# A change to a kernel

A Trainium2 kernel in raw Bass. Each change is traced through the code before it is run; then its result is given, and at the end why.

## The inputs

From the reference program:

~~~python
kernel_name = 'mk_xattn_ffn_d2_seqx_r4_2d5f15'
~~~

The reference program's inputs, by name, type and shape:

~~~text
x: float32 [8, 112, 1024]
ctx_4096: float32 [8, 375, 1024]
mask_BxSxS2_ff0: float32 [8, 112, 375]
L0_xattn_Wq: float32 [1024, 1024]
L0_xattn_bq: float32 [1024]
L0_xattn_Wk: float32 [1024, 1024]
L0_xattn_bk: float32 [1024]
L0_ffn_A: float32 [4, 16, 1024]
L0_ffn_B: float32 [4, 1024, 16]
L0_ffn_Wr: float32 [4, 1024]
L1_xattn_wq: float32 [1024, 4096]
L1_xattn_wk: float32 [1024, 1024]
L1_xattn_wv: float32 [1024, 1024]
L1_xattn_wo: float32 [4096, 1024]
L1_ffn_route_w: float32 [8, 1024]
L1_ffn_A: float32 [8, 16, 1024]
L1_ffn_Bw: float32 [8, 1024, 16]
~~~

## The kernel

This version passes the check below. Parts that the changes do not touch are left out, as marked.

~~~python
from contextlib import ExitStack
import concourse.bass as bass
from concourse import mybir
F32 = mybir.dt.float32
F32R = mybir.dt.float32r
ALU = mybir.AluOpType
ACT = mybir.ActivationFunctionType
AX = mybir.AxisListType.X
P = 128
BATCH, SEQ, DIM = 8, 112, 1024
KEYS = 375
KEYS_EVEN = 376
KEY_TILES, KEY_TILE = 3, 125
CH = DIM // P
TOK = BATCH * SEQ
HALF = TOK // 2
QUAD = HALF // SEQ
GROUPS, PER_GROUP = 8, 4
HEADS = GROUPS * PER_GROUP
L0_EXPERTS, L0_TOP = 4, 2
L1_EXPERTS, L1_TOP = 8, 1
RANK = 16
# ... lines 23 to 29 left out
def f32(ap):
    return ap.bitcast(F32)
def take_waits(eng, passed):
    eng.sem_inc(passed, 1)
# ... lines 34 to 37 left out
        self.normed = sem(f"{name}_normed")
        self.turned = sem(f"{name}_turned")
# ... lines 40 to 76 left out
        self.turned = sem(f"{name}_mturned")
# ... lines 78 to 100 left out
    first = e * RANK
# ... lines 102 to 140 left out
        last = pe.matmul(mid[:, 0:width], xnt[:, c, :], aw[:, c, :], start=(c == 0), stop=(c == CH - 1))
# ... lines 142 to 151 left out
def split_product(pe, out, stationary, moving, first, last):
    for i, (a, b) in enumerate(PASSES):
        mm = pe.matmul(out, stationary[a], moving[b], start=(first and i == 0),
                       stop=(last and i == 2))
# ... lines 156 to 164 stand in the diff
            return ctx.enter_context(nc.sbuf_tensor(name, shape, dt))
        def sem(name, ctx=outer):
            return ctx.enter_context(nc.semaphore(name))
        banks = [outer.enter_context(nc.psum_tensor(f"bank{i}", [P, 512], F32)) for i in range(8)]
# ... lines 169 to 174 left out
        k.kt_dram, k.v_dram, k.q_dram, k.x2_dram = kt_dram, v_dram, q_dram, x2_dram
        k.banks, k.passed = banks, sem("passed")
        k.ident, k.minus_half = sb("ident", [P, P]), sb("minus_half", [SEQ, 1])
        with ExitStack() as heads, ExitStack() as layer0:
            k.qp = sb("qp_then_xn3", [P, CH, TOK], ctx=layer0)
            k.qb = sb("q_dot_bk", [1, TOK], ctx=layer0)
            share_operands(nc, k, layer0)
            query_phase(nc, k)
# ... lines 183 to 190 stand in the diff
            query1_phase(nc, k, first)
            layer0.close()
            attention_phase(nc, k, first)
def share_operands(nc, k, ctx):
    sb, pair, sem = buffers_of(nc, ctx)
    both = pair("shared_operand", [P, CH * TOK])
    slot, half = CH * KEYS_EVEN, CH * HALF
# ... lines 198 to 200 left out
    k.qp_split = [x[:, slot:slot + CH * SEQ].rearrange("p (c t) -> p c t", c=CH) for x in both]
    k.qb_split = [x[0:1, slot + CH * SEQ:slot + (CH + 1) * SEQ] for x in both]
    k.xn3 = [[x[:, h * half:(h + 1) * half].rearrange("p (c t) -> p c t", c=CH) for h in range(2)] for x in both]
    k.raw = sb("raw_weights_then_ctx_rows", [P, KEY_TILES, DIM])
    k.w_first = pair("w_first", [P, 2, DIM])
    k.c_raw = sb("ctx_raw", [P, 2, 2, KEYS_EVEN])
def weight_tile(k, n):
    return [x[:, n] for x in k.w_first] if n < 2 else [x[:, n - 2] for x in k.w_rest]
# ... lines 209 to 213 left out
def buffers_of(nc, ctx, side="left"):
    def sb(name, shape, dt=F32):
        return ctx.enter_context(nc.sbuf_tensor(name, shape, dt, side=side))
    def pair(name, shape):
        return [ctx.enter_context(nc.sbuf_tensor(f"{name}_{p}", shape, F32R, side=side)) for p in ("high", "low")]
    def sem(name):
        return ctx.enter_context(nc.semaphore(name))
# ... lines 221 to 223 left out
        sb, pair, sem = buffers_of(nc, ctx)
        bank = k.banks
# ... lines 226 to 228 left out
        xn, raw = k.xn1, k.raw
# ... lines 230 to 238 left out
        w_in = [sem(f"b_w_in{i}") for i in range(2)]
        w_high = sem("b_w_high")
        w_low = sem("b_w_low")
        acc = sem("b_acc")
        q_high = sem("b_q_high")
# ... lines 244 to 247 left out
        c_in = [sem(f"b_c_in{i}") for i in range(2)]
        c_high, c_low = sem("b_c_high"), sem("b_c_low")
        FIRST = ((0, 0), (1, 0), (0, 1), (1, 1))
# ... lines 251 to 284 left out
            def weight_high(i, slot, used):
                act.wait_ge(w_in[slot], 16 * i + 16)
                act.wait_ge(acc, used)
                act.activation(k.w_first[0][:, slot], raw[:, slot], ACT.Copy).then_inc(w_high, 1)
# ... lines 289 to 338 left out
            def weight_low(i, slot):
                pool.wait_ge(w_high, 2 * i + slot + 1)
                pool.tensor_tensor(k.w_first[1][:, slot], raw[:, slot], f32(k.w_first[0][:, slot]),
                                   ALU.subtract).then_inc(w_low, 1)
# ... lines 343 to 364 left out
            def rows_low(n):
                for j in range(2):
                    dve.wait_ge(s1.evacuated, 2 * n + j + 1)
                    at = slice(SEQ * n, SEQ * (n + 1))
                    dve.tensor_tensor(xn[1][:, 4 * j:4 * j + 4, at],
                                      bank[4 + 2 * (n % 2) + j][:, 0:HALF].rearrange("p (c t) -> p c t", c=4),
                                      f32(xn[0][:, 4 * j:4 * j + 4, at]), ALU.subtract).then_inc(xn_low, 1)
# ... lines 372 to 452 left out
def key_phase(nc, k):
    with ExitStack() as ctx:
        sb, pair, sem = buffers_of(nc, ctx)
# ... lines 456 to 462 stand in the diff
        w_low = sem("k_w_low")
        c_in = [sem(f"k_c_in{i}") for i in range(2)]
        c_high = sem("k_c_high")
        c_low = sem("k_c_low")
        q_high = sem("k_q_high")
        q_low = sem("k_q_low")
# ... lines 469 to 480 stand in the diff
                for j in js:
                    sp.wait_ge(c_low, pairs * (b - 1) + j + 1)
# ... lines 483 to 492 stand in the diff
                sp.dma_start(k.raw[:, c % 3], k.wv1[:, c, :]).then_inc(w_in[c % 3], 16)
            with sp.Fori(0, GROUPS // 2 - 1) as i:
                for t in range(2):
                    sp.wait_ge(w_low, 2 * i + t + 2)
# ... lines 497 to 525 stand in the diff
                    act.wait_ge(w_in[t], 16 * i + 16)
# ... lines 527 to 547 stand in the diff
            with pool.Fori(0, GROUPS // 2 - 1) as i:
                for t in range(2):
# ... lines 550 to 562 stand in the diff
            dve.sem_inc(ready, 2)
# ... lines 564 to 581 stand in the diff
            def batch(b, t):
                for g in range(GROUPS):
                    pe.wait_ge(read, GROUPS * b + g + 1)
                    if g >= 1:
                        pe.wait_ge(w_low, g + 2)
                    for c in range(CH):
                        if g == 0 and c % 2 == 0 and not (known(b) and b == 0):
                            pe.wait_ge(c_low, pairs * (b - 1) + c // 2 + 3)
                        mm = split_product(pe, bank[g][:, 0:KEYS_EVEN],
                                           [p[:, c * P:(c + 1) * P] for p in weight_tile(k, g)],
                                           [p[t][:, c, :] for p in k.ctx_ring], c == 0, c == CH - 1)
                    mm.then_inc(acc, 1)
# ... lines 594 to 598 left out
def rotate(dve, product, cos, sin, straight, crossed):
    half = P // 2
    dve.tensor_tensor(straight, product, cos, ALU.mult)
    dve.tensor_tensor(crossed[0:half], product[half:P], sin[half:P], ALU.mult)
    return dve.tensor_tensor(crossed[half:P], product[0:half], sin[0:half], ALU.mult)
def layer0_phase(nc, k):
    with ExitStack() as ctx:
        sb, pair, sem = buffers_of(nc, ctx)
        bank = k.banks
        score_bank, turn_bank, v_bank, row_banks, xn_banks = bank[0], bank[1], bank[2:4], bank[4:6], bank[6:8]
        width = L0_EXPERTS * RANK + L0_EXPERTS
        ct, cn, qp = k.ctx_ring, k.raw, k.qp_split
        wv = [weight_tile(k, c) for c in range(CH)]
        xr = sb("c_x_rows", [SEQ, 2, DIM])
        qb = k.qb_split
        ones = sb("ones_row", [1, KEYS_EVEN], F32R)
# ... lines 615 to 621 stand in the diff
        aw, bw = sb("a0_sb", [P, CH, width]), sb("b0_sb", [L0_EXPERTS * RANK, DIM])
        tri = sb("tri0_sb", [SEQ, L0_EXPERTS, L0_EXPERTS])
        consts, ones_set = sem("c_consts"), sem("c_ones_set")
        c_in = [sem(f"c_c_in{i}") for i in range(2)]
        c_high, c_low = sem("c_c_high"), sem("c_c_low")
        cn_in, x_in = sem("c_cn_in"), [sem(f"c_x_in{i}") for i in range(2)]
        x_out = [sem(f"c_x_out{i}") for i in range(2)]
        q_high, q_low = sem("c_q_high"), sem("c_q_low")
# ... lines 630 to 636 stand in the diff
        x_high, x_low = sem("c_x_high"), sem("c_x_low")
        tile_used = sem("c_tile_used")
        w_in = sem("c_w_in")
# ... lines 640 to 645 stand in the diff
                batch(i, 1, True)
            batch(BATCH // 2 - 1, 0, True)
            batch(BATCH // 2 - 1, 1, False)
        @block.sync
        def _(sp):
            def load_ctx(b):
                for j in range(pairs):
                    sp.wait_ge(c_low, pairs * b + j + 1)
                    sp.dma_start(k.c_raw[:, j % 2], k.ctx_t[b, :, 2 * j:2 * j + 2, :]).then_inc(c_in[j % 2], 16)
# ... lines 655 to 664 left out
            sp.wait_ge(w_low, 1)
            load_cn(0)
# ... lines 667 to 676 stand in the diff
                for p in range(3):
# ... lines 678 to 685 left out
                sp.wait_ge(sl.added, 2 * b + 2)
# ... lines 687 to 694 stand in the diff
        @block.scalar
# ... lines 696 to 702 stand in the diff
                    split_ctx_high(act, k, j, slot, c_high)
            def next_x_high(js):
# ... lines 705 to 707 left out
            def query_high(b):
                act.activation(qp[0], k.qp[:, :, bass.ds(SEQ * b, SEQ)], ACT.Copy).then_inc(q_high, 1)
                act.activation(qb[0], k.qb[:, bass.ds(SEQ * b, SEQ)], ACT.Copy).then_inc(q_high, 1)
# ... lines 711 to 716 stand in the diff
                b = 2 * i + t
# ... lines 718 to 724 stand in the diff
                if ahead:
# ... lines 726 to 765 left out
        def _(pool):
            pool.sem_inc(c_low, pairs + 2)
            pool.sem_inc(q_low, 1)
            def ctx_low(b, slot):
                for j in range(pairs):
                    pool.wait_ge(c_high, pairs * b + j + 1)
                    split_ctx_low(pool, k, j, slot, c_low)
# ... lines 773 to 785 left out
            def batch(i, t, ahead):
                b = 2 * i + t
                if ahead:
                    query_low(b + 1)
                    ctx_low(b + 1, 1 - t)
                norm_rstd(pool, sn, ln, 2 * b, 0, k.minus_half[:, :])
                if not ahead:
                    for j in range(pairs):
                        at = slice(2 * j, 2 * j + 2)
                        pool.wait_ge(x_high, j + 1)
                        pool.tensor_tensor(k.xn3[1][0][:, at, :], k.qp[:, at, 0:HALF], f32(k.xn3[0][0][:, at, :]),
                                           ALU.subtract).then_inc(x_low, 1)
                    pool.wait_ge(w_high, 2)
                    pool.tensor_tensor(k.w_first[1][:, 0], k.raw[:, 0], f32(k.w_first[0][:, 0]),
                                       ALU.subtract).then_inc(w_low, 1)
                norm_rstd(pool, sn, ln, 2 * b + 1, 0, k.minus_half[:, :])
            batches(pool, batch)
        @block.vector
# ... lines 804 to 812 stand in the diff
                dve.wait_ge(exped, b + 1)
# ... lines 814 to 819 stand in the diff
                    dve.scalar_tensor_tensor(out=xr[:, t, cols], in0=row_banks[h][0:SEQ, :], scalar=inv[:, 0:1],
                                             in1=xr[:, t, cols], op0=ALU.mult,
                                             op1=ALU.add).then_inc(attn_added, 1)
# ... lines 823 to 830 stand in the diff
                    dve.tensor_tensor(xr[:, t, cols], row_banks[h][0:SEQ, :], xr[:, t, cols],
                                      ALU.add).then_inc(sl.added, 1)
# ... lines 833 to 838 stand in the diff
            def batch(i, t, ahead):
# ... lines 840 to 846 stand in the diff
                        if beside and c == CH - 2:
# ... lines 848 to 892 left out
def query1_phase(nc, k, first):
    with ExitStack() as ctx:
        sb, pair, sem = buffers_of(nc, ctx)
        bank = k.banks[4:8]
# ... lines 897 to 903 stand in the diff
        w_high, w_low = sem("d_w_high"), sem("d_w_low")
# ... lines 905 to 913 stand in the diff
            with eng.Fori(1, LAST) as i:
# ... lines 915 to 917 left out
            for n, other in enumerate(beside):
                if other:
                    other()
                if n < 4:
                    half_tile(4 * LAST + n, LAST, n // 2, n % 2)
        @block.sync
# ... lines 924 to 932 stand in the diff
            load_w(0, 0)
# ... lines 934 to 936 left out
            def head_pair(i, more):
                for t in range(2):
                    if more:
                        load_w(i, t)
                    for h in range(2):
                        store(4 * i + 2 * t + h, i, t, h)
            with sp.Fori(1, LAST - 1) as i:
                head_pair(i, True)
            for s in stored:
# ... lines 946 to 952 stand in the diff
            for s in w_in:
                act.sem_inc(s, 16)
            act.sem_inc(w_high, 1)
            act.activation(k.w_first[0][:, 1], k.raw[:, 1], ACT.Copy).then_inc(w_high, 1)
            for j in range(CH // 2):
                at = slice(2 * j, 2 * j + 2)
                act.activation(k.xn3[0][1][:, at, :], k.qp[:, at, HALF:TOK], ACT.Copy).then_inc(x_high, 1)
            def weight_high(i, t, used):
# ... lines 961 to 984 stand in the diff
            dve.sem_inc(ready, 2)
            for s in stored:
                dve.sem_inc(s, 16)
            for j in range(CH // 2):
                at = slice(2 * j, 2 * j + 2)
                dve.wait_ge(x_high, j + 1)
                dve.tensor_tensor(k.xn3[1][1][:, at, :], k.qp[:, at, HALF:TOK], f32(k.xn3[0][1][:, at, :]),
# ... lines 992 to 999 stand in the diff
                dve.wait_ge(ready, unit + 1)
# ... lines 1001 to 1008 stand in the diff
                lambda: first.mask_scores(dve, 0, 0, (0, 1)),
                lambda: first.mask_scores(dve, 0, 0, (2, 3)),
# ... lines 1011 to 1027 left out
def known(s):
    return isinstance(s, int)
def half_of(s, u):
    return s // 2 if known(s) else (s - u % 2) // 2
class AttentionSteps:
    def __init__(self, nc, ctx, k):
        sb, pair, sem = buffers_of(nc, ctx, "right")
# ... lines 1035 to 1056 stand in the diff
        self.turned = sem("e_turned")
# ... lines 1058 to 1100 stand in the diff
            split_product(pe, self.s_bank[h % 2][0:SEQ, 0:KEYS_EVEN], [x[:, t, h, :] for x in self.q],
                          [x[:, t, :] for x in self.kt], True, True).then_inc(self.scored, 1)
# ... lines 1103 to 1115 left out
    def exps(self, act, s, u, heads):
        t = u % 2
        for h in heads:
            act.wait_ge(self.negated, 4 * s + h + 1)
            act.activation(self.s_buf[:, t, h, :], self.s_buf[:, t, h, :], ACT.Exp, bias=self.nm[:, t, h:h + 1],
                           accum_out=self.total[:, t, h:h + 1]).then_inc(self.exped, 1)
    def normalise(self, dve, s, u):
# ... lines 1123 to 1126 left out
        for h in range(PER_GROUP):
            dve.tensor_scalar(self.s_buf[:, t, h, :], self.s_buf[:, t, h, :], self.inv[:, t, h:h + 1], None,
# ... lines 1129 to 1149 stand in the diff
    with ExitStack() as ctx:
        sb, pair, sem = buffers_of(nc, ctx)
        bank = k.banks
        p_bank, o_bank, y_bank = bank[2:5], bank[5], bank[6:8]
        H = PER_GROUP
        STEPS = GROUPS * BATCH
        k.yt = sb("y_t", [P, CH, TOK])
        raw_wo = sb("e_raw_wo", [P, 2, H, 256])
        wo = pair("e_wo", [P, 4, H, 256])
# ... lines 1159 to 1165 stand in the diff
        o_high, o_low = sem("e_o_high"), sem("e_o_low")
        y_acc = sem("e_y_acc")
# ... lines 1168 to 1179 left out
        def _(sp):
            def load_wo(b, g, early):
                if not (early and b < 2):
                    sp.wait_ge(wo_low, 4 * g + b - 1)
# ... lines 1184 to 1192 stand in the diff
            for q_stored in first.q_stored:
                sp.wait_ge(q_stored, 16 + 16 * HEADS // 2)
            steps(sp, step)
        @block.scalar
        def _(act):
# ... lines 1198 to 1205 stand in the diff
                        act.wait_ge(o_acc, s)
                    act.activation(pt[0][:, c, :], p_bank[c][0:KEY_TILE, 0:HALF], ACT.Copy).then_inc(pt_high, 1)
                if more:
# ... lines 1209 to 1215 stand in the diff
                if u < 4:
                    act.wait_ge(wo_in[u % 2], 16 * (2 * g + u // 2) + 16)
                    if not (known(s) and s < 4):
                        act.wait_ge(y_acc, 2 * s - 6)
                    act.activation(wo[0][:, u], raw_wo[:, u % 2], ACT.Copy).then_inc(wo_high, 1)
            steps(act, step)
# ... lines 1222 to 1232 stand in the diff
                                       ALU.subtract).then_inc(wo_low, 1)
                if known(s) and s < 4:
# ... lines 1235 to 1280 left out
        def _(pe):
# ... lines 1282 to 1292 left out
            def step(s, u, g):
# ... lines 1294 to 1308 left out
                    project(s, u, 0)
                if more:
# ... lines 1311 to 1317 stand in the diff
                    pe.wait_ge(pt_low, 3 * s + c + 1)
                    mm = split_product(pe, o_bank[:, 0:HALF], [x[:, t, c, :] for x in v],
# ... lines 1320 to 1328 left out
    bank = k.banks
# ... lines 1330 to 1501 left out
~~~

## The check

Each version is built for the chip and then run in the instruction-level simulator with its race detector on. The run must end, and the outputs must be finite and agree with the reference within bounds. A version can fail by a data race, a semaphore race, a deadlock, NaN or inf, wrong values, a read of memory that it has not written, or a refusal by the build. The simulator fills memory that was never written with NaN and refuses most reads of bytes that still belong to an earlier tile. The race detector takes semaphore waits and drains, with what follows from them, as order. Queue order serves between TensorE's matmuls and transposes, except in the row-tile case below; on another engine it does not order a compute instruction's write after an earlier compute instruction's read, whatever the distance. It also counts as data races, when nothing orders them, two engines on one PSUM bank and 32-partition quadrant, reads included; two matmuls from different row tiles of one tiling mode into one bank and quadrant; and two Pool instructions in which different Q7 cores both read or both write the same 16 partitions, the cores being counted from each operand's start partition. A wait on an engine's compute instruction covers its earlier compute instructions. Most reads of SBUF or PSUM bytes last written under another tensor's name are refused, padding included.

## Change 1, to the kernel above

~~~diff
--- before.py
+++ after.py
@@ -156,9 +156,9 @@
     return mm
 def build(nc, x, ctx_nat, ctx_t, mask, wq0_t, wk0, bq, bk, a0, b0, wq1, wk1, wv1, wo1, a1, b1,
           rope_q, rope_k, ident_in, tri0_in, tri1_in, out):
-    kt_dram = nc.dram_tensor("k_rotated", (BATCH, GROUPS, P, KEYS_EVEN), F32, kind="Internal").ap()
-    v_dram = nc.dram_tensor("v_rows", (BATCH, KEY_TILES, KEY_TILE, DIM), F32, kind="Internal").ap()
-    q_dram = nc.dram_tensor("q_rotated", (HEADS, P, TOK), F32, kind="Internal").ap()
+    kt_dram = nc.dram_tensor("k_rotated", (BATCH, GROUPS, P, 2, KEYS_EVEN), F32, kind="Internal").ap()
+    v_dram = nc.dram_tensor("v_rows", (BATCH, GROUPS, KEY_TILE, KEY_TILES, 2, P), F32, kind="Internal").ap()
+    q_dram = nc.dram_tensor("q_rotated", (HEADS, P, BATCH, 2, SEQ), F32, kind="Internal").ap()
     x2_dram = nc.dram_tensor("x_after_layer0", (BATCH, SEQ, DIM), F32, kind="Internal").ap()
     with ExitStack() as outer:
         def sb(name, shape, dt=F32, ctx=outer):
@@ -183,8 +183,9 @@
             with ExitStack() as context:
                 keep, keep_pair, keep_sem = buffers_of(nc, context)
                 k.w_rest = keep_pair("w_rest", [P, CH - 2, DIM])
-                k.k_rotated = keep("k_rotated_sb", [P, 4, KEYS_EVEN])
-                k.k_stored = [keep_sem(f"k_stored{i}") for i in range(4)]
+                k.parts = keep("k_parts_then_v_rows", [P, 2 * DIM], F32R)
+                k.k_parts = k.parts[:, 0:4 * KEYS_EVEN].rearrange("p (s a k) -> p s a k", s=2, a=2)
+                k.k_stored = [keep_sem(f"k_stored{i}") for i in range(2)]
                 key_phase(nc, k)
                 layer0_phase(nc, k)
             first = AttentionSteps(nc, heads, k)
@@ -456,7 +457,8 @@
         bank = k.banks
         rope = sb("k_rope", [P, 2, KEYS_EVEN])
         straight, crossed = sb("k_straight", [P, 2, KEYS_EVEN]), sb("k_crossed", [P, 2, KEYS_EVEN])
-        rotated, stored = k.k_rotated, k.k_stored
+        rotated = sb("k_rotated_sb", [P, 2, KEYS_EVEN])
+        parts, stored = k.k_parts, k.k_stored
         consts = sem("k_consts")
         w_in = [sem(f"k_w_in{i}") for i in range(3)]
         w_high = sem("k_w_high")
@@ -469,12 +471,16 @@
         acc = sem("k_acc")
         read = sem("k_read")
         ready = sem("k_ready")
+        key_high, key_low = sem("k_key_high"), sem("k_key_low")
         block = ctx.enter_context(nc.Block())
         pairs = CH // 2
-        def two_by_two(eng, batch):
-            with eng.Fori(0, BATCH // 2) as i:
+        LAST = BATCH - 1
+        def batches(eng, batch):
+            with eng.Fori(0, BATCH // 2 - 1) as i:
+                batch(2 * i, 0)
                 batch(2 * i + 1, 1)
-                batch(2 * i + 2, 0)
+            batch(LAST - 1, 0)
+            batch(LAST, 1)
         @block.sync
         def _(sp):
             def load_ctx(b, source, js=range(pairs)):
@@ -483,10 +489,10 @@
                     sp.dma_start(k.c_raw[:, j % 2], k.ctx_t[source, :, 2 * j:2 * j + 2, :]).then_inc(
                         c_in[j % 2], 16)
             def store_head(b, g):
-                sp.wait_ge(ready, GROUPS * b + g + 3)
-                sp.dma_start(k.kt_dram[b, g], rotated[:, g % 4]).then_inc(stored[g % 4], 16)
-            def store(b):
-                for g in range(GROUPS):
+                sp.wait_ge(key_low, GROUPS * b + g + 3)
+                sp.dma_start(k.kt_dram[b, g], f32(parts[:, g % 2])).then_inc(stored[g % 2], 16)
+            def store(b, gs=range(GROUPS)):
+                for g in gs:
                     store_head(b, g)
             def load_wv(c):
                 sp.wait_ge(w_low, GROUPS + 1 if c < 3 else GROUPS + c - 1)
@@ -497,29 +503,35 @@
                     sp.dma_start(k.raw[:, t], k.wk1[2 * i + t + 2].rearrange("p c m -> p (c m)")).then_inc(
                         w_in[t], 16)
             sp.dma_start(rope[:, :, :], k.rope_k).then_inc(consts, 16)
+            def batch(b, source):
+                load_ctx(b + 1, source, (0, 1))
+                store(b, (0,))
+                load_ctx(b + 1, source, (2, 3))
+                store(b, range(1, GROUPS))
             with sp.Fori(0, BATCH // 2 - 1) as i:
-                load_ctx(2 * i + 1, 2 * i + 1)
-                store(2 * i)
-                load_ctx(2 * i + 2, 2 * i + 2)
-                store(2 * i + 1)
-            load_ctx(BATCH - 1, BATCH - 1)
+                batch(2 * i, 2 * i + 1)
+                batch(2 * i + 1, 2 * i + 2)
+            batch(LAST - 1, LAST)
             load_ctx(BATCH, 0, (0, 1))
             for c in range(3):
                 load_wv(c)
-            store(BATCH - 2)
+            store(LAST, (0,))
             load_ctx(BATCH, 0, (2, 3))
-            for g in range(GROUPS):
-                store_head(BATCH - 1, g)
-                if g + 3 < CH:
-                    load_wv(g + 3)
+            for g in range(1, GROUPS):
+                store_head(LAST, g)
+                if 3 <= g + 2 < CH:
+                    load_wv(g + 2)
             sp.wait_ge(w_in[1], 16 * (GROUPS // 2 - 1 + 3))
         @block.scalar
         def _(act):
-            def ctx_high(b, slot):
-                act.wait_ge(acc, GROUPS * b + GROUPS)
-                for j in range(pairs):
-                    act.wait_ge(c_in[j % 2], 16 * (2 * (b - 1) + j // 2) + 16)
+            def ctx_high(b, slot, js):
+                for j in js:
+                    act.wait_ge(c_in[j % 2], 16 * (2 * b + j // 2) + 16)
                     split_ctx_high(act, k, j, slot, c_high)
+            def head_high(b, g):
+                act.wait_ge(ready, GROUPS * b + g + 3)
+                act.wait_ge(stored[g % 2], 16 * (GROUPS // 2 * b + g // 2) + 16)
+                act.activation(parts[:, g % 2, 0, :], rotated[:, g % 2], ACT.Copy).then_inc(key_high, 1)
             act.activation(k.w_first[0][:, 1], k.raw[:, 1], ACT.Copy).then_inc(w_high, 1)
             with act.Fori(0, GROUPS // 2 - 1) as i:
                 for t in range(2):
@@ -527,21 +539,36 @@
                     take_waits(act, k.passed)
                     act.activation(k.w_rest[0][:, bass.ds(2 * i + t, 1)], k.raw[:, t:t + 1],
                                    ACT.Copy).then_inc(w_high, 1)
-            two_by_two(act, ctx_high)
-            act.activation(k.qp_split[0], k.qp[:, :, 0:SEQ], ACT.Copy).then_inc(q_high, 1)
-            for c in range(CH - 1):
-                before = GROUPS // 2 - 1 if c % 3 < 2 else 0
-                act.wait_ge(w_in[c % 3], 16 * (before + c // 3) + 16)
-                act.wait_ge(acc, 16 + GROUPS * (BATCH - 1) + c + 1)
-                act.activation(weight_tile(k, c)[0], k.raw[:, c % 3], ACT.Copy).then_inc(w_high, 1)
+            def batch(b, t):
+                last = known(b) and b == LAST
+                act.wait_ge(acc, GROUPS * b + 2 * GROUPS)
+                ctx_high(b, 1 - t, (0, 1))
+                head_high(b, 0)
+                ctx_high(b, 1 - t, (2, 3))
+                if last:
+                    act.activation(k.qp_split[0], k.qp[:, :, 0:SEQ], ACT.Copy).then_inc(q_high, 1)
+                for g in range(GROUPS):
+                    if g:
+                        head_high(b, g)
+                    if last and g < CH - 1:
+                        before = GROUPS // 2 - 1 if g % 3 < 2 else 0
+                        act.wait_ge(w_in[g % 3], 16 * (before + g // 3) + 16)
+                        act.wait_ge(acc, 16 + GROUPS * LAST + g + 1)
+                        act.activation(weight_tile(k, g)[0], k.raw[:, g % 3], ACT.Copy).then_inc(w_high, 1)
+            batches(act, batch)
         @block.gpsimd
         def _(pool):
             pool.sem_inc(w_low, 2)
             pool.sem_inc(c_low, 2)
-            def ctx_low(b, slot):
-                for j in range(pairs):
-                    pool.wait_ge(c_high, pairs * (b - 1) + j + 1)
+            pool.sem_inc(key_low, 2)
+            def ctx_low(b, slot, js):
+                for j in js:
+                    pool.wait_ge(c_high, pairs * b + j + 1)
                     split_ctx_low(pool, k, j, slot, c_low)
+            def head_low(b, g):
+                pool.wait_ge(key_high, GROUPS * b + g + 1)
+                pool.tensor_tensor(parts[:, g % 2, 1, :], rotated[:, g % 2], f32(parts[:, g % 2, 0, :]),
+                                   ALU.subtract).then_inc(key_low, 1)
             pool.wait_ge(w_high, 1)
             pool.tensor_tensor(k.w_first[1][:, 1], k.raw[:, 1], f32(k.w_first[0][:, 1]),
                                ALU.subtract).then_inc(w_low, 1)
@@ -550,13 +577,17 @@
                     pool.wait_ge(w_high, 2 * i + t + 2)
                     pool.tensor_tensor(k.w_rest[1][:, bass.ds(2 * i + t, 1)], k.raw[:, t:t + 1],
                                        f32(k.w_rest[0][:, bass.ds(2 * i + t, 1)]), ALU.subtract).then_inc(w_low, 1)
-            two_by_two(pool, ctx_low)
-            pool.wait_ge(q_high, 1)
-            pool.tensor_tensor(k.qp_split[1], k.qp[:, :, 0:SEQ], f32(k.qp_split[0]), ALU.subtract).then_inc(q_low, 1)
-            for c in range(CH - 1):
-                high, low = weight_tile(k, c)
-                pool.wait_ge(w_high, GROUPS + c)
-                pool.tensor_tensor(low, k.raw[:, c % 3], f32(high), ALU.subtract).then_inc(w_low, 1)
+            def batch(b, t):
+                ctx_low(b, 1 - t, (0, 1))
+                head_low(b, 0)
+                ctx_low(b, 1 - t, (2, 3))
+                if known(b) and b == LAST:
+                    pool.wait_ge(q_high, 1)
+                    pool.tensor_tensor(k.qp_split[1], k.qp[:, :, 0:SEQ], f32(k.qp_split[0]),
+                                       ALU.subtract).then_inc(q_low, 1)
+                for g in range(1, GROUPS):
+                    head_low(b, g)
+            batches(pool, batch)
         @block.vector
         def _(dve):
             dve.sem_inc(read, 8)
@@ -564,18 +595,24 @@
             for s in stored:
                 dve.sem_inc(s, 16)
             dve.wait_ge(consts, 16)
-            with dve.Fori(0, BATCH // 2) as i:
-                for t in range(2):
-                    for g in range(GROUPS):
-                        n = GROUPS * (2 * i + t) + g
-                        dve.wait_ge(acc, n + 17)
-                        dve.wait_ge(ready, n + 1)
-                        rotate(dve, bank[g][:, 0:KEYS_EVEN], rope[:, 0, :], rope[:, 1, :],
-                               straight[:, g % 2], crossed[:, g % 2]).then_inc(read, 1)
-                        dve.wait_ge(read, n + 9)
-                        dve.wait_ge(stored[g % 4], 16 * (2 * (2 * i + t) + g // 4) + 16)
-                        dve.tensor_tensor(rotated[:, g % 4], straight[:, g % 2], crossed[:, g % 2],
-                                          ALU.add).then_inc(ready, 1)
+            def value_weight_low(c):
+                high, low = weight_tile(k, c)
+                dve.wait_ge(w_high, GROUPS + c)
+                dve.tensor_tensor(low, k.raw[:, c % 3], f32(high), ALU.subtract).then_inc(w_low, 1)
+            def batch(b, t):
+                for g in range(GROUPS):
+                    n = GROUPS * b + g
+                    dve.wait_ge(acc, n + 17)
+                    dve.wait_ge(ready, n + 1)
+                    rotate(dve, bank[g][:, 0:KEYS_EVEN], rope[:, 0, :], rope[:, 1, :],
+                           straight[:, g % 2], crossed[:, g % 2]).then_inc(read, 1)
+                    dve.wait_ge(read, n + 9)
+                    dve.wait_ge(key_low, n + 1)
+                    dve.tensor_tensor(rotated[:, g % 2], straight[:, g % 2], crossed[:, g % 2],
+                                      ALU.add).then_inc(ready, 1)
+                    if known(b) and b == LAST and g >= 1:
+                        value_weight_low(g - 1)
+            batches(dve, batch)
         @block.tensor
         def _(pe):
             pe.sem_inc(acc, 16)
@@ -615,7 +652,7 @@
         nmax, total, inv = sb("c_nmax", [SEQ, 1]), sb("c_total", [SEQ, 1]), sb("c_inv", [SEQ, 1])
         e = sb("c_exp", [SEQ, KEYS_EVEN])
         et = sb("c_exp_t", [KEY_TILE, KEY_TILES, SEQ])
-        v_out = sb("v_out", [KEY_TILE, 2, 512])
+        v_out = k.parts[0:KEY_TILE].rearrange("p (s g a d) -> p s g a d", s=2, g=GROUPS // 2, a=2)
         ln = NormBuffers(sb, "ln23", 1)
         xnt = sb("xn2_t", [P, CH, SEQ])
         lora = LoraBuffers(sb, "lora0", L0_EXPERTS)
@@ -630,7 +667,7 @@
         scored, maxed, exped = sem("c_scored"), sem("c_maxed"), sem("c_exped")
         e_turned, e_staged = sem("c_e_turned"), sem("c_e_staged")
         v_acc = sem("c_v_acc")
-        v_read = sem("c_v_read")
+        v_high, v_low = sem("c_v_high"), sem("c_v_low")
         v_stored = [sem(f"c_v_stored{i}") for i in range(2)]
         attended, inverted, attn_added = sem("c_attended"), sem("c_inverted"), sem("c_attn_added")
         sn, sl = NormSems(sem, "ln23"), LoraSems(sem, "lora0")
@@ -640,6 +677,8 @@
         w_high, w_low = sem("c_w_high"), sem("c_w_low")
         block = ctx.enter_context(nc.Block())
         pairs = CH // 2
+        def v_rows(p):
+            return v_bank[p % 2][0:KEY_TILE, :].rearrange("p (g d) -> p g d", g=GROUPS // 2)
         def batches(eng, batch):
             with eng.Fori(0, BATCH // 2 - 1) as i:
                 batch(i, 0, True)
@@ -667,10 +706,11 @@
             def batch(i, t, ahead):
                 b = 2 * i + t
                 def store_v(p):
-                    sp.wait_ge(v_read, 6 * b + p + 3)
+                    sp.wait_ge(v_low, 6 * b + p + 3)
                     kt, h = divmod(p, 2)
-                    sp.dma_start(k.v_dram[b, kt, :, h * 512:(h + 1) * 512],
-                                 v_out[:, p % 2]).then_inc(v_stored[p % 2], 16)
+                    at = slice(h * GROUPS // 2, (h + 1) * GROUPS // 2)
+                    sp.dma_start(k.v_dram[b, at, :, kt].rearrange("g p a d -> p g (a d)"),
+                                 f32(v_out[:, p % 2]).rearrange("p g a d -> p g (a d)")).then_inc(v_stored[p % 2], 16)
                 if ahead:
                     load_ctx(b + 1)
                     load_rows(i + t, 1 - t)
@@ -687,8 +727,6 @@
                 sp.dma_start(k.x2_dram[b], xr[:, t]).then_inc(x_out[t], 16)
                 store_v(5)
             batches(sp, batch)
-            for s in k.k_stored:
-                sp.wait_ge(s, 16 + 16 * BATCH * GROUPS // 4)
             for t in range(2):
                 sp.wait_ge(v_stored[t], 16 + 16 * 3 * BATCH)
                 sp.wait_ge(x_out[t], 16 + 16 * BATCH // 2)
@@ -696,7 +734,6 @@
         def _(act):
             for s in v_stored:
                 act.sem_inc(s, 16)
-            act.sem_inc(v_read, 2)
             def ctx_high(b, slot, js):
                 for j in js:
                     act.wait_ge(c_in[j % 2], 16 * (2 * b + j // 2) + 16)
@@ -711,6 +748,8 @@
             for s in c_in:
                 act.sem_inc(s, 16 * pairs // 2)
             act.sem_inc(c_high, pairs)
+            for s in k.k_stored:
+                act.wait_ge(s, 16 + 16 * BATCH * GROUPS // 2)
             act.activation(qb[0], k.qb[:, 0:SEQ], ACT.Copy).then_inc(q_high, 2)
             act.activation(wv[CH - 1][0], k.raw[:, (CH - 1) % 3], ACT.Copy).then_inc(w_high, 1)
             def batch(i, t, ahead):
@@ -718,7 +757,7 @@
                 def read_v(p):
                     act.wait_ge(v_acc, 6 * b + p + 1)
                     act.wait_ge(v_stored[p % 2], 16 * (3 * b + p // 2) + 16)
-                    act.activation(v_out[:, p % 2], v_bank[p % 2][0:KEY_TILE, :], ACT.Copy).then_inc(v_read, 1)
+                    act.activation(v_out[:, p % 2, :, 0, :], v_rows(p), ACT.Copy).then_inc(v_high, 1)
                 act.wait_ge(maxed, b + 1)
                 act.activation(e[:, 0:KEYS], score_bank[0:SEQ, 0:KEYS], ACT.Exp, bias=nmax[:, :],
                                accum_out=total[:, :]).then_inc(exped, 1)
@@ -804,9 +843,14 @@
         def _(dve):
             for s in x_out:
                 dve.sem_inc(s, 16)
+            dve.sem_inc(v_low, 2)
             dve.memset(f32(ones[:, :]), 1.0).then_inc(ones_set, 1)
             def batch(i, t, ahead):
                 b = 2 * i + t
+                def rows_low(p):
+                    dve.wait_ge(v_high, 6 * b + p + 1)
+                    dve.tensor_tensor(v_out[:, p % 2, :, 1, :], v_rows(p), f32(v_out[:, p % 2, :, 0, :]),
+                                      ALU.subtract).then_inc(v_low, 1)
                 dve.wait_ge(scored, b + 1)
                 dve.tensor_reduce(nmax[:, :], score_bank[0:SEQ, 0:KEYS], AX, ALU.max,
                                   negate=True).then_inc(maxed, 1)
@@ -814,6 +858,8 @@
                 dve.reciprocal(inv[:, :], total[:, :]).then_inc(inverted, 1)
                 dve.wait_ge(inverted, b + 1)
                 dve.wait_ge(x_in[t], 16 * i + 16)
+                rows_low(0)
+                rows_low(1)
                 for h in range(2):
                     dve.wait_ge(attended, 2 * b + h + 1)
                     cols = slice(h * 512, (h + 1) * 512)
@@ -823,8 +869,11 @@
                 dve.wait_ge(attn_added, 2 * b + 2)
                 norm_moments(dve, sn, ln, 2 * b, 0, xr[:, t], k.passed)
                 norm_apply(dve, sn, ln, 2 * b, 0, xr[:, t])
+                rows_low(2)
+                rows_low(3)
                 dve.wait_ge(consts, 48)
                 lora_gates(dve, sl, lora, b, score_bank[0:SEQ], tri[:, :, :], L0_TOP, True)
+                rows_low(4)
                 for h in range(2):
                     dve.wait_ge(sl.up, 2 * b + h + 1)
                     cols = slice(h * 512, (h + 1) * 512)
@@ -833,6 +882,7 @@
                 dve.wait_ge(sl.added, 2 * b + 2)
                 norm_moments(dve, sn, ln, 2 * b + 1, 0, xr[:, t], k.passed)
                 norm_apply(dve, sn, ln, 2 * b + 1, 0, xr[:, t])
+                rows_low(5)
             batches(dve, batch)
         @block.tensor
         def _(pe):
@@ -840,7 +890,7 @@
                 b = 2 * i + t
                 def v_piece(p, beside=None):
                     kt, h = divmod(p, 2)
-                    pe.wait_ge(v_read, 6 * b + p + 1)
+                    pe.wait_ge(v_low, 6 * b + p + 1)
                     for c in range(CH):
                         if p == 0 and c == CH - 1:
                             pe.wait_ge(w_low, 1)
@@ -897,7 +947,7 @@
         w = [x[:, :, :].rearrange("p s (c m) -> p s c m", c=CH) for x in k.w_first]
         rope = sb("q_rope", [P, 2, SEQ])
         straight, crossed = sb("q_straight", [P, 2, HALF]), sb("q_crossed", [P, 2, HALF])
-        rotated, stored = first.q_rotated, first.q_stored
+        rotated, parts, stored = first.q_rotated, first.q_parts, first.q_stored
         consts = sem("d_consts")
         x_high, x_low = sem("d_x_high"), sem("d_x_low")
         w_in = [sem(f"d_w_in{i}") for i in range(2)]
@@ -905,9 +955,12 @@
         acc = sem("d_acc")
         read = sem("d_read")
         ready = sem("d_ready")
+        head_high, head_low = sem("d_head_high"), sem("d_head_low")
         FIRST = ((0, 0), (1, 0), (0, 1), (1, 1))
         block = ctx.enter_context(nc.Block())
         LAST = HEADS // 2 - 1
+        def by_batch(ap):
+            return ap.rearrange("p (b t) -> p b t", b=QUAD)
         def half_tiles(eng, half_tile, beside=(None,) * 5):
             for unit, (t, h) in enumerate(FIRST):
                 half_tile(unit, 0, t, h)
@@ -924,9 +977,9 @@
         def _(sp):
             sp.dma_start(rope[:, :, :], k.rope_q).then_inc(consts, 16)
             def store(unit, i, t, h):
-                sp.wait_ge(ready, unit + 3)
-                sp.dma_start(k.q_dram[2 * i + t, :, h * HALF:(h + 1) * HALF],
-                             rotated[:, 2 * t + h]).then_inc(stored[2 * t + h], 16)
+                sp.wait_ge(head_low, unit + 3)
+                sp.dma_start(k.q_dram[2 * i + t, :, h * QUAD:(h + 1) * QUAD],
+                             f32(parts[:, 2 * t + h])).then_inc(stored[2 * t + h], 16)
             def load_w(i, t):
                 sp.wait_ge(w_low, 2 * i + t + 3)
                 sp.dma_start(k.raw[:, t], k.wq1[2 * i + t + 2].rearrange("p c m -> p (c m)")).then_inc(w_in[t], 16)
@@ -946,7 +999,6 @@
                 sp.wait_ge(s, 16 + 16 * PER_GROUP // 2)
             first.load(sp)
             head_pair(LAST - 1, True)
-            first.load_next(sp)
             head_pair(LAST, False)
         @block.scalar
         def _(act):
@@ -961,24 +1013,56 @@
                 act.wait_ge(w_in[t], 16 * i + 16)
                 act.wait_ge(acc, used)
                 act.activation(k.w_first[0][:, t], k.raw[:, t], ACT.Copy).then_inc(w_high, 1)
+            def high(unit, i, t, h):
+                act.wait_ge(ready, unit + 3)
+                act.wait_ge(stored[2 * t + h], 16 * i + 16)
+                take_waits(act, k.passed)
+                act.activation(parts[:, 2 * t + h, :, 0, :], by_batch(rotated[:, unit % 2 if known(unit) else h]),
+                               ACT.Copy).then_inc(head_high, 1)
             weight_high(1, 0, 7)
+            high(0, 0, *FIRST[0])
             weight_high(1, 1, 8)
-            with act.Fori(2, HEADS // 2) as i:
+            for unit in range(1, 4):
+                high(unit, 0, *FIRST[unit])
+            def head_pair(i, more):
                 for t in range(2):
-                    weight_high(i, t, 4 * i + 2 * t + 2)
-            first.split_high(act)
+                    high(4 * i + 2 * t, i, t, 0)
+                    if more:
+                        weight_high(i + 1, t, 4 * i + 2 * t + 6)
+                    high(4 * i + 2 * t + 1, i, t, 1)
+            with act.Fori(1, LAST) as i:
+                head_pair(i, True)
+            for n in range(4):
+                high(4 * LAST + n, LAST, n // 2, n % 2)
+                if n < 2:
+                    first.exps(act, 0, 0, (2 * n, 2 * n + 1))
         @block.gpsimd
         def _(pool):
             pool.sem_inc(w_low, 3)
-            pool.wait_ge(w_high, 2)
-            pool.tensor_tensor(k.w_first[1][:, 1], k.raw[:, 1], f32(k.w_first[0][:, 1]),
-                               ALU.subtract).then_inc(w_low, 1)
-            with pool.Fori(1, HEADS // 2) as i:
+            pool.sem_inc(head_low, 2)
+            def weight_low(i, t):
+                pool.wait_ge(w_high, 2 * i + t + 1)
+                pool.tensor_tensor(k.w_first[1][:, t], k.raw[:, t], f32(k.w_first[0][:, t]),
+                                   ALU.subtract).then_inc(w_low, 1)
+            def low(unit, t, h):
+                pool.wait_ge(head_high, unit + 1)
+                pool.tensor_tensor(parts[:, 2 * t + h, :, 1, :], by_batch(rotated[:, unit % 2 if known(unit) else h]),
+                                   f32(parts[:, 2 * t + h, :, 0, :]), ALU.subtract).then_inc(head_low, 1)
+            weight_low(0, 1)
+            weight_low(1, 0)
+            low(0, *FIRST[0])
+            weight_low(1, 1)
+            for unit in range(1, 4):
+                low(unit, *FIRST[unit])
+            def head_pair(i, more):
                 for t in range(2):
-                    pool.wait_ge(w_high, 2 * i + t + 1)
-                    pool.tensor_tensor(k.w_first[1][:, t], k.raw[:, t], f32(k.w_first[0][:, t]),
-                                       ALU.subtract).then_inc(w_low, 1)
-            first.split_low(pool)
+                    low(4 * i + 2 * t, t, 0)
+                    if more:
+                        weight_low(i + 1, t)
+                    low(4 * i + 2 * t + 1, t, 1)
+            with pool.Fori(1, LAST) as i:
+                head_pair(i, True)
+            head_pair(LAST, False)
         @block.vector
         def _(dve):
             dve.sem_inc(read, 4)
@@ -992,8 +1076,6 @@
                                   ALU.subtract).then_inc(x_low, 1)
             dve.wait_ge(consts, 16)
             cos, sin = (rope[:, j, :].unsqueeze(1).broadcast_to([P, QUAD, SEQ]) for j in range(2))
-            def by_batch(ap):
-                return ap.rearrange("p (b t) -> p b t", b=QUAD)
             def rotated_half(unit, i, t, h):
                 slot = unit % 2 if known(unit) else h
                 dve.wait_ge(acc, unit + 5)
@@ -1001,8 +1083,8 @@
                 rotate(dve, by_batch(bank[2 * t + h][:, 0:HALF]), cos, sin,
                        by_batch(straight[:, slot]), by_batch(crossed[:, slot])).then_inc(read, 1)
                 dve.wait_ge(read, unit + 5)
-                dve.wait_ge(stored[2 * t + h], 16 * i + 16)
-                dve.tensor_tensor(rotated[:, 2 * t + h], straight[:, slot], crossed[:, slot],
+                dve.wait_ge(head_low, unit + 1)
+                dve.tensor_tensor(rotated[:, slot], straight[:, slot], crossed[:, slot],
                                   ALU.add).then_inc(ready, 1)
             half_tiles(dve, rotated_half, (
                 lambda: first.take_mask(dve),
@@ -1035,22 +1117,23 @@
         self.k = k
         self.s_bank = k.banks[0:2]
         H = PER_GROUP
-        self.raw_q, self.raw_k = sb("e_raw_q", [P, 2, H, SEQ]), sb("e_raw_k", [P, 2, KEYS_EVEN])
-        self.raw_v = sb("e_raw_v", [KEY_TILE, 2, KEY_TILES, P])
-        self.q, self.kt = pair("e_q", [P, 2, H, SEQ]), pair("e_k", [P, 2, KEYS_EVEN])
-        self.v = pair("e_v", [KEY_TILE, 2, KEY_TILES, P])
+        self.q_both, self.k_both = sb("e_q", [P, 2, H, 2, SEQ], F32R), sb("e_k", [P, 2, 2, KEYS_EVEN], F32R)
+        self.v_both = sb("e_v", [KEY_TILE, 2, KEY_TILES, 2, P], F32R)
+        self.q = [self.q_both[:, :, :, p, :] for p in range(2)]
+        self.kt = [self.k_both[:, :, p, :] for p in range(2)]
+        self.v = [self.v_both[:, :, :, p, :] for p in range(2)]
         self.mask = sb("e_mask", [SEQ, BATCH, KEYS])
         self.s_buf = sb("e_scores", [SEQ, 2, H, KEYS])
         self.mx, self.nm = sb("e_max", [SEQ, 2, H]), sb("e_nmax", [SEQ, 2, H])
         self.total, self.inv = sb("e_total", [SEQ, 2, H]), sb("e_inv", [SEQ, 2, H])
         self.rows = sb("q_rotated_then_x_rows", [P, X_SLOTS, DIM])
-        self.q_rotated = self.rows[:, 0:2, :].rearrange("p s d -> p (s d)")[:, 0:4 * HALF].rearrange(
-            "p (n t) -> p n t", n=4)
+        flat = self.rows[:, :, :].rearrange("p s d -> p (s d)")
+        self.q_rotated = flat[:, 0:2 * HALF].rearrange("p (n t) -> p n t", n=2)
+        self.q_parts = flat[:, 2 * HALF:10 * HALF].bitcast(F32R).rearrange(
+            "p (n b a t) -> p n b a t", n=4, b=QUAD, a=2)
         self.q_stored = [sem(f"e_q_stored{i}") for i in range(4)]
         self.mask_in = sem("e_mask_in")
         self.q_in, self.k_in, self.v_in = ([sem(f"e_{n}_in{i}") for i in range(2)] for n in ("q", "k", "v"))
-        self.qk_high, self.qk_low = sem("e_qk_high"), sem("e_qk_low")
-        self.v_high, self.v_low = sem("e_v_high"), sem("e_v_low")
         self.scored, self.masked = sem("e_scored"), sem("e_masked")
         self.negated, self.exped = sem("e_negated"), sem("e_exped")
         self.inverted, self.normed = sem("e_inverted"), sem("e_normed")
@@ -1058,43 +1141,20 @@
         self.o_acc = sem("e_o_acc")
     def load_qk(self, sp, s, b, g):
         if not (known(s) and s < 2):
-            sp.wait_ge(self.qk_low, 2 * s - 2)
-        sp.dma_start(self.raw_q[:, b % 2], self.k.q_dram[bass.ds(PER_GROUP * g, PER_GROUP), :,
-                                                         b * SEQ:(b + 1) * SEQ].rearrange(
-            "h p t -> p h t")).then_inc(self.q_in[b % 2], 16)
-        sp.dma_start(self.raw_k[:, b % 2], self.k.kt_dram[b, g]).then_inc(self.k_in[b % 2], 16)
+            sp.wait_ge(self.scored, 4 * s - 4)
+        sp.dma_start(f32(self.q_both[:, b % 2]), self.k.q_dram[bass.ds(PER_GROUP * g, PER_GROUP), :, b].rearrange(
+            "h p a t -> p h a t")).then_inc(self.q_in[b % 2], 16)
+        sp.dma_start(f32(self.k_both[:, b % 2]), self.k.kt_dram[b, g]).then_inc(self.k_in[b % 2], 16)
     def load_v(self, sp, s, b, g):
         if not (known(s) and s < 2):
-            sp.wait_ge(self.v_low, s - 1)
-        sp.dma_start(self.raw_v[:, b % 2], self.k.v_dram[b, :, :, bass.ds(P * g, P)].rearrange(
-            "c p d -> p c d")).then_inc(self.v_in[b % 2], 16)
-    def qk_high_part(self, act, s, u):
-        t = u % 2
-        act.wait_ge(self.q_in[t], 16 * half_of(s, u) + 16)
-        if not (known(s) and s < 2):
-            act.wait_ge(self.scored, 4 * s - 4)
-        act.activation(self.q[0][:, t], self.raw_q[:, t], ACT.Copy).then_inc(self.qk_high, 1)
-        act.wait_ge(self.k_in[t], 16 * half_of(s, u) + 16)
-        act.activation(self.kt[0][:, t], self.raw_k[:, t], ACT.Copy).then_inc(self.qk_high, 1)
-    def v_high_part(self, act, s, u):
-        t = u % 2
-        act.wait_ge(self.v_in[t], 16 * half_of(s, u) + 16)
-        if not (known(s) and s < 2):
-            act.wait_ge(self.o_acc, s - 1)
-        act.activation(self.v[0][:, t], self.raw_v[:, t], ACT.Copy).then_inc(self.v_high, 1)
-    def qk_low_part(self, pool, s, u):
-        t = u % 2
-        for n, (raw, (high, low)) in enumerate(((self.raw_q, self.q), (self.raw_k, self.kt))):
-            pool.wait_ge(self.qk_high, 2 * s + n + 1)
-            pool.tensor_tensor(low[:, t], raw[:, t], f32(high[:, t]), ALU.subtract).then_inc(self.qk_low, 1)
-    def v_low_part(self, pool, s, u):
-        t = u % 2
-        pool.wait_ge(self.v_high, s + 1)
-        pool.tensor_tensor(self.v[1][:, t], self.raw_v[:, t], f32(self.v[0][:, t]),
-                           ALU.subtract).then_inc(self.v_low, 1)
+            sp.wait_ge(self.o_acc, s - 1)
+        sp.dma_start(f32(self.v_both[:, b % 2]), self.k.v_dram[b, g]).then_inc(self.v_in[b % 2], 16)
     def scores(self, pe, s, u, heads):
         t = u % 2
-        pe.wait_ge(self.qk_low, 2 * s + 2)
+        if heads[0] == 0:
+            pe.wait_ge(self.q_in[t], 16 * half_of(s, u) + 16)
+            pe.wait_ge(self.k_in[t], 16 * half_of(s, u) + 16)
+            take_waits(pe, self.k.passed)
         for h in heads:
             if not (known(s) and s < 1 and h < 2):
                 pe.wait_ge(self.masked, 4 * s + h - 1)
@@ -1129,21 +1189,9 @@
                               ALU.mult).then_inc(self.normed, 1)
     def load(self, sp):
         sp.dma_start(self.mask[:, :, :], self.k.mask.rearrange("b q s -> q b s")).then_inc(self.mask_in, 16)
-        self.load_qk(sp, 0, 0, 0)
-        self.load_qk(sp, 1, 1, 0)
-        self.load_v(sp, 0, 0, 0)
-    def load_next(self, sp):
-        self.load_qk(sp, 2, 2, 0)
-        self.load_v(sp, 1, 1, 0)
-    def split_high(self, act):
-        self.qk_high_part(act, 0, 0)
-        self.v_high_part(act, 0, 0)
-        self.qk_high_part(act, 1, 1)
-        self.exps(act, 0, 0, range(PER_GROUP))
-    def split_low(self, pool):
-        self.qk_low_part(pool, 0, 0)
-        self.v_low_part(pool, 0, 0)
-        self.qk_low_part(pool, 1, 1)
+        for b in range(2):
+            self.load_qk(sp, b, b, 0)
+            self.load_v(sp, b, b, 0)
     def take_mask(self, dve):
         dve.wait_ge(self.mask_in, 16)
 def attention_phase(nc, k, first):
@@ -1159,7 +1207,7 @@
         pt = pair("e_p_t", [KEY_TILE, KEY_TILES, H * SEQ])
         ot = pair("e_o_t", [P, 2, H, HALF])
         s_buf, v = first.s_buf, first.v
-        turned, normed, o_acc, v_low = first.turned, first.normed, first.o_acc, first.v_low
+        turned, normed, o_acc, v_in = first.turned, first.normed, first.o_acc, first.v_in
         wo_in = [sem(f"e_wo_in{i}") for i in range(2)]
         wo_high, wo_low = sem("e_wo_high"), sem("e_wo_low")
         pt_high, pt_low = sem("e_pt_high"), sem("e_pt_low")
@@ -1184,9 +1232,8 @@
                 sp.dma_start(raw_wo[:, b % 2], k.wo1[g, :, :, b * 256:(b + 1) * 256]).then_inc(wo_in[b % 2], 16)
             def step(s, u, g):
                 last = known(s) and s >= STEPS - 4
-                if not (last and s + 3 >= STEPS):
-                    first.load_qk(sp, s + 3, (u + 3) % 8, g + (u + 3) // 8)
                 if not (last and s + 2 >= STEPS):
+                    first.load_qk(sp, s + 2, (u + 2) % 8, g + (u + 2) // 8)
                     first.load_v(sp, s + 2, (u + 2) % 8, g + (u + 2) // 8)
                 if u < 4:
                     load_wo(u, g, known(s))
@@ -1198,8 +1245,6 @@
             def step(s, u, g):
                 last = known(s) and s >= STEPS - 4
                 more = not (last and s + 1 >= STEPS)
-                if not (last and s + 2 >= STEPS):
-                    first.qk_high_part(act, s + 2, (u + 2) % 8)
                 for c in range(KEY_TILES):
                     act.wait_ge(turned, 3 * s + c + 1)
                     if not (known(s) and s < 1):
@@ -1209,7 +1254,6 @@
                     first.exps(act, s + 1, (u + 1) % 8, (0, 1))
                 if more:
                     first.exps(act, s + 1, (u + 1) % 8, (2, 3))
-                    first.v_high_part(act, s + 1, (u + 1) % 8)
                 act.wait_ge(o_acc, s + 1)
                 act.activation(ot[0][:, (u // 4) % 2, :, (u % 4) * SEQ:(u % 4 + 1) * SEQ],
                                o_bank[:, 0:HALF].rearrange("p (h t) -> p h t", h=H), ACT.Copy).then_inc(o_high, 1)
@@ -1222,11 +1266,6 @@
         @block.gpsimd
         def _(pool):
             def step(s, u, g):
-                last = known(s) and s >= STEPS - 4
-                if not (last and s + 2 >= STEPS):
-                    first.qk_low_part(pool, s + 2, (u + 2) % 8)
-                if not (last and s + 1 >= STEPS):
-                    first.v_low_part(pool, s + 1, (u + 1) % 8)
                 if u < 4:
                     pool.wait_ge(wo_high, 4 * g + u + 1)
                     pool.tensor_tensor(wo[1][:, u], raw_wo[:, u % 2], f32(wo[0][:, u]),
@@ -1311,7 +1350,7 @@
                     first.scores(pe, s + 1, (u + 1) % 8, (2, 3))
                 if adds:
                     project(s, u, 1)
-                pe.wait_ge(v_low, s + 1)
+                pe.wait_ge(v_in[t], 16 * half_of(s, u) + 16)
                 if not (known(s) and s < 1):
                     pe.wait_ge(o_low, s)
                 for c in range(KEY_TILES):
~~~

### Trace

1. Hunks, in order.
- DRAM scratch: `kt_dram`, `v_dram`, `q_dram` gain an axis of 2 (high, low).
- `k.parts` [128, 2048] F32R replaces `k_rotated`; two `k_stored`.
- Key phase: `rotated` has 2 slots; `key_high`/`key_low` are new; the batch loops, store order and value weights change, with low parts of value weights moved to DVE.
- Layer 0: `v_out` becomes a view of `k.parts`; ACT writes high, DVE `rows_low` writes low; `v_low` replaces `v_read`; the `k_stored` wait moves to ACT.
- Query1: `q_rotated` 2 slots, `q_parts` 4 slots in `rows`; `head_high`/`head_low` are new; `first.load` takes steps 0 and 1.
- Attention: raw buffers and split parts go; DMA fills `q_both`, `k_both`, `v_both`; PE waits on `q_in`, `k_in`, `v_in`.

2. Shapes. `k_parts` takes 4*376 = 1504 of 2048. `v_out` is 2*4*2*128 = 2048. `store_v` slices groups 0:4 or 4:8, giving [125, 4, 256] on both sides. `q_parts` is `flat[:, 896:4480]`, 3584 = 4*4*2*112. It needs `X_SLOTS` of at least 5; that constant is left out and is not guessed at. The q load is [128, 4, 2, 112] both ways, the k load [128, 2, 376], the v load [125, 3, 2, 128]. All agree.

3. Space. The key phase gains 8192 + 3008 - 6016 = 5184 bytes. The printed buffers sum to: shared pair 57344, `w_rest` 49152, `qp` 28672, `w_first` 16384, raw 12288, `c_raw` 6016, qb 3584, ident 516, parts 8192, key locals 12032. That is 194180, well under about 212,800. Layer 0 drops 4096 for `v_out` and gains 2176. The right-hand side shrinks by 9664.

4. Are key slots reused safely? Unit n = 8b+g. `ready` and `key_low` start at 2. DVE writes `rotated[n%2]` after `key_low >= n+1`, which is unit n-2's Pool subtraction, itself after ACT's read. ACT writes high after `ready >= n+3` and `stored[g%2] >= 16*(4b+g//2)+16`: n=0 needs 16, g=2 needs 32, and n=63 needs 16*31+16 = 512, all reachable. The store waits `key_low >= n+3`, so both halves exist. Closed.

5. Context staging. Batch b now prepares b+1. ACT's `acc >= 8b+16` means batch b-1 has left ring slot 1-t. Load pair j waits `c_low >= 4b+j+1`, pair j-2's split. The last trip b=7, j=2 needs `c_in` 16*15+16 = 256, and eight batches of two loads per slot give 256. SP puts store 0 between the load pairs; that store needs batch b's head 0, whose context was prepared one trip earlier. No cycle.

6. Does `w_low`, now raised by Pool and DVE, race? Pool reaches 2+7 = 9. DVE's first increment follows `w_high >= 8`; ACT gives that after `w_in`, whose load waited `w_low >= 9`. So every Pool increment precedes DVE's. `load_wv(c)` for c >= 3 waits 7+c, which is `value_weight_low(c-3)`, the previous user of raw slot c%3. The final `w_in[1]` is 16*6 = 96, from three old loads plus c=1,4,7. Closed.

7. Can batch 7 lock? `value_weight_low(0)` runs after DVE head 1 and needs `w_high` 8, issued by ACT at g=0. `load_wv(3)` follows store 1 and that subtraction; ACT needs it only at g=3. `load_wv(7)` follows store 5. At g=7 DVE needs `w_high` 14, from ACT's g=6. Each need points backwards. Tile writes follow `acc >= 16+56+g+1`, PE's last read of tile g. No lock.

8. Layer 0. ACT waits `k_stored` 16+16*32 = 528 per slot, exactly 32 stores each, before its first `v_out` write. DVE's low write follows `v_high`. `parts` keeps one name. PE waits `v_low >= 6b+p+1`, meaning piece p-2 has been read by ACT then DVE, so the bank has one engine at a time. The next `read_v` waits for the store. DVE has only one PSUM tensor input. The unseen ACT and PE ordering limits the deadlock check; printed DVE calls wait only on their own piece, and pieces 0 and 1 precede `attended`.

9. Query1 start. ACT waits `acc` 7 before `high(0)`. PE's units 0 to 3 use four banks with `read` preset 4, so it gets there. `weight_high(1,1)` needs `load_w(0,1)`; SP lines 934 to 936 are left out, so that order is not visible. Unit 2 on DVE needs `head_low` 3, Pool's `low(0)`, which comes before `weight_low(1,1)`.

10. Middle and last trips. At i=1, t=0 ACT waits `w_in` 48 (preset 16 plus two loads) and `acc` 10, which is PE unit 5; Pool waits `w_high` 5, its match. Units 60 to 63 use slots 0,1,0,1, the same rule on DVE, ACT and Pool. ACT's exps for heads 0,1 need DVE's mask call before unit 61; heads 2,3 need the one before unit 62. `high(61)` precedes the second exps. No cycle.

11. Is q in DRAM before loading? `stored >= 48` covers heads 0 to 3. Stores of one slot are serialised by ACT's `stored` wait. Later groups load only after `q_stored` 272 = 16+256.

12. Attention slots. The load for s+2 waits `scored >= 4s+4`, all of step s, and `o_acc >= s+1`. PE waits 16*half_of+16 on each slot: step 0 needs 16, step 2 needs 32, step 63 needs 512, matching 32 loads. Scores for s+1 use data requested at s-1. The last steps skip s+2 >= 64. `passed` is only incremented in the printed code.

13. Is a DMA into an F32R operand through `f32(...)` legal? The bits came from ACT, Pool or DVE outputs of F32R dtype, so they are already rounded, which settles the values but not whether the build allows the view. `dve.memset(f32(ones...))` also fills an F32R matmul row through such a view, but it is a memset and not a DMA. Values stay the same.

14. Forecast: no printed fault. The riskiest new access is ACT and DVE writing `v_out` over the key parts; `act.wait_ge(s, 16 + 16 * BATCH * GROUPS // 2)` closes it. What remains is `X_SLOTS` and the unseen queue orders in layer 0 and SP's query1 start. The version should pass.

Verdict before the run: it passes the check (chance of passing: 83 in 100).

### Result

The version passed the check. It also gave the right result on a Trainium2 chip.

## Why change 1 passed

A near version deadlocked:

~~~text
DeadlockException: Deadlock detected!
simulate(): machine quiescent with 11 timeline(s) still parked — deadlock:
  Core 0: ACT waits for DVE, DVE waits for ACT.
  The program has branches, so an instruction said to be still to come may never run.
  Core 0: ACT is stuck at I-5860 (EventSemaphore, just before kernel.py:1020): d_ready (Sem219) is 65 and must be >= 66. DVE I-6098 (TensorTensor, kernel.py:1085) would add 1, but comes 10 instructions after I-6085, where DVE is stuck.
[cut]
~~~

From that version to this one:

~~~diff
--- before.py
+++ after.py
@@ -1033,6 +1033,8 @@
             with act.Fori(1, LAST) as i:
                 head_pair(i, True)
-            head_pair(LAST, False)
-            first.exps(act, 0, 0, range(PER_GROUP))
+            for n in range(4):
+                high(4 * LAST + n, LAST, n // 2, n % 2)
+                if n < 2:
+                    first.exps(act, 0, 0, (2 * n, 2 * n + 1))
         @block.gpsimd
         def _(pool):
~~~

The weak place is the end of the query phase, where ACT now has two jobs that depend on DVE. `high` waits `ready >= unit + 3`, and `exps` waits `negated` from DVE. DVE, in `half_tiles`, runs one callable before each of units 60 to 63.

The near version ran all four `high` calls before any `exps`. Its message fits that order. `d_ready` starts at 2, so 65 means units 0 to 62 are done. The wait for 66 is `high(63)`. DVE is parked before the addition for unit 63 and waits for ACT. The fourth callable is among the left-out lines; likely it normalises step 0 and waits for `exped`, which ACT would raise only after `high(63)`.

The passing version keeps it right with `if n < 2:` and `first.exps(act, 0, 0, (2 * n, 2 * n + 1))`. Heads 0 and 1 follow `high(60)` and need the mask call before unit 61. Heads 2 and 3 follow `high(61)` and need the mask call before unit 62. All four are therefore issued before ACT waits for unit 62, and DVE can go on to unit 63. The deciding rule comes from the code and the message: each engine waits in its own program order, so the two orders must interleave without a cycle.

The trace in hindsight. The forecast was right. Step 10 decided it: it placed the exps for heads 0,1 and 2,3 against the mask calls before units 61 and 62 and found that they fit. It did not ask what DVE's fourth callable, before unit 63, needs from ACT, and that is where the near version stopped. Its "No cycle" was therefore reached without the wait that matters most, and step 14 named the `v_out` reuse as the riskiest access instead. Steps 2, 8 and 9 left `X_SLOTS`, the ACT and PE order in layer 0 and SP's start of the query phase open in left-out lines; the passing run settles that these build and end without deadlock.

To carry over. When a change gives an engine a new wait on another engine inside a tail that already exchanges work between the two, write both program orders side by side to the last unit, including every callable placed between units, and check that each result is issued before the wait that depends on it.
